# A change to a kernel

A Trainium2 kernel in raw Bass. Each change is traced through the code before it is run; then its result is given, and at the end why.

## The inputs

The reference program's inputs, by name, type and shape:

~~~text
L0_attn_x: float32 [4, 512, 256]
L0_attn_W_q: float32 [256, 256]
L0_attn_W_k: float32 [256, 256]
L0_attn_W_v: float32 [256, 256]
L0_attn_W_o: float32 [256, 256]
L0_ffn_Wr: float32 [256, 12]
L0_ffn_br: float32 [12]
L0_ffn_w1: float32 [12, 256, 640]
L0_ffn_b1: float32 [12, 640]
L0_ffn_w2: float32 [12, 640, 256]
L0_ffn_b2: float32 [12, 256]
L0_ffn_Wp1: float32 [256, 128]
L0_ffn_bp1: float32 [128]
L0_ffn_Wp2: float32 [128, 1]
L0_ffn_bp2: float32 [1]
L1_attn_kv_k: float32 [32, 128, 256]
L1_attn_kv_v: float32 [32, 128, 256]
L1_attn_Wq: float32 [256, 256]
L1_attn_Wo: float32 [256, 256]
L1_ffn_gate_w: float32 [8, 256]
L1_ffn_w_gate: float32 [8, 256, 176]
L1_ffn_w_up: float32 [8, 256, 176]
L1_ffn_w_down: float32 [8, 176, 256]
L1_ffn_shgate_w: float32 [256]
L1_ffn_shw_gate: float32 [256, 352]
L1_ffn_shw_up: float32 [256, 352]
L1_ffn_shw_down: float32 [352, 256]
~~~

## The kernel

This version passes the check below. Parts that the changes do not touch are left out, as marked.

~~~python
from contextlib import ExitStack
import concourse.bass as bass
from concourse import mybir
F32 = mybir.dt.float32
F32R = mybir.dt.float32r
BF16 = mybir.dt.bfloat16
U32 = mybir.dt.uint32
I32 = mybir.dt.int32
ACT = mybir.ActivationFunctionType
ALU = mybir.AluOpType
X = mybir.AxisListType.X
P = 128
D = 256
KD = D // P
NB = 4
S = 512
NT = NB * S // P
TB = S // P
EPS = 1e-5
E0, TOP0, I0 = 12, 3, 640
NI = I0 // P
HEADS, DH = 16, 16
KEYS = 4096
NKT = KEYS // P
HG = 4
NG = HEADS // HG
PARTS = 3
SIDE = 6
ROWS = SIDE * DH + PARTS
Q_PART = [0, 1, 2, 0, 1, 0]
K_PART = [0, 0, 0, 1, 1, 2]
VC = DH + 1
E1, TOP1, H1, HS1 = 8, 2, 176, 352
W1C = E1 * H1 + HS1
NSL = W1C // HS1
ND = -(-W1C // P)
DR = W1C - (ND - 1) * P
def build(nc, a, out):
    with ExitStack() as ctx:
        l2 = ctx.enter_context(ExitStack())
        def sb(name, shape, dt=F32, stack=ctx, side=None):
            return stack.enter_context(nc.sbuf_tensor(name, shape, dt, side=side))
        def sem(name):
            return ctx.enter_context(nc.semaphore(name))
        ps = ctx.enter_context(nc.psum_tensor("banks", [P, 8, 512], F32))
        kparts = nc.dram_tensor("key_parts", [PARTS, D, KEYS], BF16, kind="Internal").ap()
        qparts = nc.dram_tensor("query_parts", [PARTS, D, NB * S], BF16, kind="Internal").ap()
        x = sb("x", [P, NT, D])
        ident = sb("ident", [P, P])
        xn = sb("xn", [P, TB, D])
        xnT = sb("xnT", [P, KD, S])
# ... lines 52 to 59 left out
        step = sem("vector_step")
        def sems(names):
            return [sem(n) for n in names.split()]
        def clear(*used):
            with nc.Block() as block:
                @block.gpsimd
                def _(pool):
                    for s in used:
                        pool.sem_clear(s)
        class Chain:
            def __init__(self, dve):
                self.dve, self.n = dve, 0
            def __call__(self, ins):
                ins.then_inc(step, 1)
                self.n += 1
            def wait(self):
                self.dve.wait_ge(step, self.n)
        def f32(t):
            return t.bitcast(F32)
        class Lane:
            def __init__(self, tag, bank, xn, xnT, stack):
                self.bank, self.xn, self.xnT = bank, xn, xnT
                self.stats = sb("stats" + tag, [P, TB, 6], F32, stack)
                self.meanvar = sb("meanvar" + tag, [P, TB, 2], F32, stack)
                self.vareps = sb("vareps" + tag, [P, TB], F32, stack)
# ... lines 85 to 91 stand in the diff
            for t in range(TB):
# ... lines 93 to 104 stand in the diff
        def norm_scalar(act, n, L):
            act.wait_ge(L.turned, n + 1)
            for k in range(KD):
                nc.scalar.copy(L.xnT[:, k, :], ps[:, L.bank + k, :]).then_inc(L.taken, 1)
        def norm_tensor(pe, n, L):
            for t in range(TB):
                pe.wait_ge(L.norm_done, TB * n + t + 1)
                for k in range(KD):
                    last = nc.tensor.transpose(ps[:, L.bank + k, t * P:(t + 1) * P], L.xn[:, t, k * P:(k + 1) * P], ident[:])
            last.then_inc(L.turned, 1)
        main = Lane("", 0, xn, xnT, ctx)
        def choice_buffers(stack, nt):
            shapes = dict(z=[nt, E0], ez=[nt, E0], zmax=[nt], zsum=[nt], zrec=[nt], probs=[nt, E0], top=[nt, 8], topi=[nt, 8],
# ... lines 118 to 143 stand in the diff
            ch(nc.vector.tensor_copy(topf[:, 0:nt], topi[:, 0:nt]))
            ch.wait()
            for k in range(ntop):
                ch(nc.vector.tensor_tensor(hit[:, k, 0:nt, 0:ne], iota[:, 0:ne].unsqueeze(1).to_broadcast([P, nt, ne]),
                                           topf[:, 0:nt, k:k + 1].to_broadcast([P, nt, ne]), ALU.is_equal))
        with ExitStack() as l0:
# ... lines 150 to 171 left out
            def split_expert(eng, ops, i, done, before):
# ... lines 173 to 175 left out
                ops.tensor_tensor(w1l[i][:], w1f[:], f32(w1h[i][:]), ALU.subtract).then_inc(done, 1)
                ops.tensor_tensor(w2l[i][:], w2f[:], f32(w2h[i][:]), ALU.subtract).then_inc(done, 1)
            first_split = sem("first_split")
            with nc.Block() as block:
# ... lines 180 to 195 left out
                def _(pool):
                    nc.gpsimd.memset(ident[:], 0.0).then_inc(setup_done, 1)
                    pool.wait_ge(setup_done, 1)
                    nc.gpsimd.affine_select(out=ident[:], in_=ident[:], compare_op=ALU.not_equal, fill=1.0, base=0,
                                            pattern=[[-1, P]], channel_multiplier=1).then_inc(setup_done, 1)
# ... lines 201 to 209 left out
            with ExitStack() as at:
# ... lines 211 to 229 left out
                with nc.Fori(0, NB // 2) as b2i:
                    def rows_of(c):
                        return lambda t: x[:, bass.ds(2 * TB * b2i + TB * c + t, 1), :].rearrange("p o d -> p (o d)")
                    with nc.Block() as block:
# ... lines 234 to 351 left out
                        def _(dve):
# ... lines 353 to 371 left out
                            for c, L in enumerate(lanes):
                                rows = rows_of(c)
# ... lines 374 to 386 left out
                    clear(*[s for L in lanes for s in L.norm_sems + L.attn_sems])
            with ExitStack() as ex:
                hf = sb("hf", [P, 2, S], F32, ex)
                hh, hl = ([sb(f"h{n}{i}", [P, NI, S], F32R, ex) for i in range(2)] for n in "hl")
# ... lines 391 to 402 left out
                second_in, chosen_ready, z_ready, ez_ready, count_mm, cw_done, cw_turned, cw_taken, bias_mm = sems(
                    "second_in chosen_ready z_ready ez_ready count_mm cw_done cw_turned cw_taken bias_mm")
                with nc.Block() as block:
# ... lines 406 to 410 left out
                    def _(pe):
# ... lines 412 to 421 left out
                        for t in range(NT):
                            mm = nc.tensor.matmul(ps[:, t // 2, (t % 2) * D:(t % 2 + 1) * D], cwT[:, t * P:(t + 1) * P], b2[:],
                                                  start=True, stop=True)
                            if t % 2:
                                mm.then_inc(bias_mm, 1)
# ... lines 427 to 433 stand in the diff
                        ch(nc.vector.tensor_reduce(tsum[:], etop[:], X, ALU.add))
                        ch.wait()
                        ch(nc.vector.reciprocal(trec[:], tsum[:]))
                        ch.wait()
                        ch(nc.vector.tensor_tensor(wtop[:], etop[:], trec[:].unsqueeze(2).to_broadcast([P, NT, TOP0]), ALU.mult))
                        ch.wait()
                        for k in range(TOP0):
                            ch(nc.vector.tensor_tensor(whit[:, k], hit[:, k], wtop[:, :, k:k + 1].to_broadcast([P, NT, E0]), ALU.mult))
                        ch.wait()
                        for c0, src in ((0, whit), (E0, hit)):
                            ch(nc.vector.tensor_tensor(src[:, 0], src[:, 0], src[:, 1], ALU.add))
                            ch.wait()
                            nc.vector.tensor_tensor(chosen[:, :, c0:c0 + E0], src[:, 0], src[:, 2], ALU.add).then_inc(chosen_ready, 1)
                        dve.wait_ge(count_mm, 1)
                        ch(nc.vector.tensor_scalar(cnt[:], ps[:, 0, E0:2 * E0], 1.0, None, ALU.max))
                        ch.wait()
                        ch(nc.vector.reciprocal(crec[:], cnt[:]))
                        ch.wait()
                        ch(nc.vector.tensor_tensor(we[:], crec[:], ps[:, 0, 0:E0], ALU.mult))
                        ch.wait()
                        nc.vector.tensor_tensor(cw[:], chosen[:, :, E0:2 * E0], we[:].unsqueeze(1).to_broadcast([P, NT, E0]),
                                                ALU.mult).then_inc(cw_done, 1)
# ... lines 456 to 459 left out
                    def _(act):
                        act.wait_ge(z_ready, 1)
                        nc.scalar.activation(ez[:], z[:], ACT.Exp).then_inc(ez_ready, 1)
                        act.wait_ge(z_ready, 2)
                        nc.scalar.activation(etop[:], dtop[:], ACT.Exp).then_inc(ez_ready, 1)
                        for c in range(4):
                            act.wait_ge(cw_turned, c + 1)
                            nc.scalar.copy(cwT[:, c * S:(c + 1) * S], ps[0:E0, 1 + c, :]).then_inc(cw_taken, 1)
# ... lines 468 to 471 left out
                weights_in, weights_split, hidden_mm, out_mm, relu_done, parts_done, high_done, sum_done, keys_in, keys_out, key_parts = \
                    pair_sems = sems("weights_in weights_split hidden_mm out_mm relu_done parts_done high_done sum_done "
                                     "keys_in keys_out key_parts")
                STEPS = 2 * NB
                def three(out, ah, al, bh, bl, first, last):
                    nc.tensor.matmul(out, ah, bh, start=first, stop=False)
                    nc.tensor.matmul(out, ah, bl, start=False, stop=False)
                    return nc.tensor.matmul(out, al, bh, start=False, stop=last)
# ... lines 480 to 640 left out
        with ExitStack() as l1:
# ... lines 642 to 815 left out
            wdf = sb("wdf", [P, ND, D], F32, l2, "right")
# ... lines 817 to 835 left out
            def run_scores(g, last):
# ... lines 837 to 840 left out
                with nc.Block() as block:
# ... lines 842 to 943 left out
                    def _(dve):
# ... lines 945 to 948 left out
                        def unit(kind, i, u):
                            nonlocal units
                            base = 3 + 2 * (units % 2)
# ... lines 952 to 957 left out
                            elif kind == "turn_max":
                                src = ps[0:HG * TB, base, 0:P]
                                if nth(i) > 1:
                                    dve.wait_ge(rows_in, 16 * PARTS * (nth(i) - 1))
                                for s in range(PARTS):
                                    part = nc.vector.tensor_copy(mrow[:, s, :], src)
                                    if s < PARTS - 1:
                                        ch(part)
                                        ch.wait()
# ... lines 967 to 970 left out
                                        else:
                                            ch(w)
                                            ch.wait()
                                        src = mres[:]
                                part.then_inc(rows_ready, 1)
                            else:
                                view = ps[:, base, :].rearrange("p (t h c) -> p t h c", t=TB, h=HG)
                                ch(nc.vector.reciprocal(orec[:], view[:, :, :, DH]))
                                ch.wait()
                                dst = acc[:, TB * i:TB * (i + 1), bass.ds(g * HG * DH, HG * DH)].rearrange(
# ... lines 981 to 1001 left out
            with nc.Fori(0, NG - 1) as g:
                run_scores(g, False)
                clear(step, v_loaded, *q_loaded, *maxima_sems, *group_sems)
# ... lines 1005 to 1032 stand in the diff
                        if first:
# ... lines 1034 to 1040 stand in the diff
                    @block.gpsimd
                    def _(pool):
                        if front:
# ... lines 1044 to 1105 stand in the diff
                            elif n in (2, 3):
                                for t in range(2 * (n - 2), 2 * (n - 2) + 2):
                                    for k in range(KD):
                                        mm = nc.tensor.matmul(ps[:, 7, (t % 2) * D:(t % 2 + 1) * D], aT[:, k, t * P:(t + 1) * P],
                                                              wot[:, k, :], start=(k == 0), stop=(k == KD - 1))
                            elif n in (4, 5):
# ... lines 1112 to 1323 stand in the diff
    import concourse.bacc as _bacc
    from concourse import mybir as _mybir
    from concourse.bass_utils import run_bass_kernel_spmd as _run
    n = {k: _np.asarray(v) for k, v in inputs.items()}
# ... lines 1328 to 1350 left out
~~~

## The check

Each version is built for the chip and then run in the instruction-level simulator with its race detector on. The run must end, and the outputs must be finite and agree with the reference within bounds. A version can fail by a data race, a semaphore race, a deadlock, NaN or inf, wrong values, a read of memory that it has not written, or a refusal by the build. The simulator fills memory that was never written with NaN and refuses most reads of bytes that still belong to an earlier tile. The race detector takes semaphore waits and drains, with what follows from them, as order. Queue order serves between TensorE's matmuls and transposes, except in the row-tile case below; on another engine it does not order a compute instruction's write after an earlier compute instruction's read, whatever the distance. It also counts as data races, when nothing orders them, two engines on one PSUM bank and 32-partition quadrant, reads included; two matmuls from different row tiles of one tiling mode into one bank and quadrant; and two Pool instructions in which different Q7 cores both read or both write the same 16 partitions, the cores being counted from each operand's start partition. A wait on an engine's compute instruction covers its earlier compute instructions. Most reads of SBUF or PSUM bytes last written under another tensor's name are refused, padding included.

## Change 1, to the kernel above

~~~diff
--- before.py
+++ after.py
@@ -85,7 +85,7 @@
                 self.rstd = sb("rstd" + tag, [P, TB], F32, stack)
                 self.stats_done, self.aggr_done, self.var_done, self.rstd_done, self.norm_done, self.turned, self.taken = self.norm_sems = (
                     [sem(n + tag) for n in ("ln_stats", "ln_aggr", "ln_var", "ln_rstd", "ln_norm", "ln_turned", "ln_taken")])
-        def norm_vector(dve, n, rows, L):
+        def norm_stats(dve, n, rows, L):
             for t in range(TB):
                 nc.vector.bn_stats(L.stats[:, t, :], rows(t)).then_inc(L.stats_done, 1)
             dve.wait_ge(L.stats_done, TB * (n + 1))
@@ -93,12 +93,16 @@
                 nc.vector.bn_aggr(L.meanvar[:, t, :], L.stats[:, t, :]).then_inc(L.aggr_done, 1)
             dve.wait_ge(L.aggr_done, TB * (n + 1))
             nc.vector.tensor_scalar(L.vareps[:], L.meanvar[:, :, 1], EPS, None, ALU.add).then_inc(L.var_done, 1)
+        def norm_apply(dve, n, rows, L):
             dve.wait_ge(L.rstd_done, n + 1)
             if n:
                 dve.wait_ge(L.turned, n)
             for t in range(TB):
                 nc.vector.tensor_scalar(L.xn[:, t, :], rows(t), L.meanvar[:, t, 0:1], L.rstd[:, t:t + 1],
                                         ALU.subtract, ALU.mult).then_inc(L.norm_done, 1)
+        def norm_vector(dve, n, rows, L):
+            norm_stats(dve, n, rows, L)
+            norm_apply(dve, n, rows, L)
         def norm_pool(pool, n, L):
             pool.wait_ge(L.var_done, n + 1)
             nc.gpsimd.tensor_tensor(L.rstd[:], L.vareps[:], mhalf[:], ALU.pow).then_inc(L.rstd_done, 1)
@@ -118,26 +122,26 @@
                           topf=[nt, 8], dtop=[nt, TOP0], etop=[nt, TOP0], tsum=[nt], trec=[nt], wtop=[nt, TOP0],
                           hit=[TOP0, nt, E0], whit=[TOP0, nt, E0])
             return [sb(f"{n}_{nt}", [P] + sh, U32 if n == "topi" else F32, stack) for n, sh in shapes.items()]
-        def choose(dve, ch, nt, ne, ntop, z_ready, ez_ready):
-            def tiles(t):
-                return t[:, 0:nt, 0:ne]
-            def spread(t):
-                return t[:, 0:nt].unsqueeze(2).to_broadcast([P, nt, ne])
+        def spread(t, nt, ne):
+            return t[:, 0:nt].unsqueeze(2).to_broadcast([P, nt, ne])
+        def choose_start(ch, nt, ne, z_ready):
             if ch.n:
                 ch.wait()
-            ch(nc.vector.tensor_reduce(zmax[:, 0:nt], tiles(z), X, ALU.max))
+            ch(nc.vector.tensor_reduce(zmax[:, 0:nt], z[:, 0:nt, 0:ne], X, ALU.max))
             ch.wait()
-            nc.vector.tensor_tensor(tiles(z), tiles(z), spread(zmax), ALU.subtract).then_inc(z_ready, 1)
+            nc.vector.tensor_tensor(z[:, 0:nt, 0:ne], z[:, 0:nt, 0:ne], spread(zmax, nt, ne), ALU.subtract).then_inc(z_ready, 1)
+        def choose_top(dve, ch, nt, ne, ez_ready):
             dve.wait_ge(ez_ready, 1)
-            ch(nc.vector.tensor_reduce(zsum[:, 0:nt], tiles(ez), X, ALU.add))
+            ch(nc.vector.tensor_reduce(zsum[:, 0:nt], ez[:, 0:nt, 0:ne], X, ALU.add))
             ch.wait()
             ch(nc.vector.reciprocal(zrec[:, 0:nt], zsum[:, 0:nt]))
             ch.wait()
-            ch(nc.vector.tensor_tensor(tiles(probs), tiles(ez), spread(zrec), ALU.mult))
+            ch(nc.vector.tensor_tensor(probs[:, 0:nt, 0:ne], ez[:, 0:nt, 0:ne], spread(zrec, nt, ne), ALU.mult))
             ch.wait()
             for i in range(nt):
                 ch(nc.vector.max(top[:, i, :], probs[:, i, 0:ne]))
             ch.wait()
+        def choose_hits(ch, nt, ne, ntop):
             for i in range(nt):
                 ch(nc.vector.max_index(topi[:, i, :], top[:, i, :], probs[:, i, 0:ne]))
             ch.wait()
@@ -427,7 +431,9 @@
                     @block.vector
                     def _(dve):
                         ch = Chain(dve)
-                        choose(dve, ch, NT, E0, TOP0, z_ready, ez_ready)
+                        choose_start(ch, NT, E0, z_ready)
+                        choose_top(dve, ch, NT, E0, ez_ready)
+                        choose_hits(ch, NT, E0, TOP0)
                         nc.vector.tensor_tensor(dtop[:], top[:, :, 0:TOP0], top[:, :, 0:1].to_broadcast([P, NT, TOP0]),
                                                 ALU.subtract).then_inc(z_ready, 1)
                         dve.wait_ge(ez_ready, 2)
@@ -1005,28 +1011,34 @@
             run_scores(NG - 1, True)
             clear(step)
         with ExitStack() as l3:
+            CR = PARTS * (E1 + 1)
             wgate = sb("wgate", [P, KD, E1 + 1], F32, l3)
             (z, ez, zmax, zsum, zrec, probs, top, topi, topf, dtop, etop, tsum, trec, wtop, hit, whit) = choice_buffers(l3, TB)
             wgh, wgl, wuh, wul = (sb(n, [P, KD, W1C], F32R, l3) for n in ("wgh", "wgl", "wuh", "wul"))
             wdh, wdl = (sb(n, [P, ND, D], F32R, l3) for n in ("wdh", "wdl"))
             xh2, xl2 = ([sb(f"x{n}2{i}", [P, KD, S], F32R, l3) for i in range(2)] for n in "hl")
-            comb = [sb(f"comb{i}", [P, TB, E1 + 1], F32, l3) for i in range(2)]
+            combT = [sb(f"combT{i}", [CR, S], BF16, l3) for i in range(2)]
+            owner = sb("owner", [CR, W1C], BF16, l3)
+            comb = sb("comb", [P, TB, E1 + 1], F32, l3)
+            cparts = sb("cparts", [P, TB, E1 + 1, PARTS], BF16, l3)
+            cpartsf = sb("cpartsf", [P, TB, CR], F32, l3)
             ab = sb("ab", [P, TB, D], F32, l3)
             aT = sb("aT", [P, KD, S], F32, l3)
             zs = sb("zs", [P, TB], F32, l3)
             ezs = sb("ezs", [P, TB], F32, l3)
-            NTB = -(-ND // 4)
-            gate_in, wd_split, stored = sems("gate_in wd_split stored")
-            (f_turned, f_taken, f_res, gate_mm, h_turned, down_mm, silu_done, gated_done, low_done, ab_done, x_moved, y_done,
-             high_taken, last_row_free, z_ready1, ez_ready1) = trip_sems = sems(
-                "front_turned front_taken front_x gate_mm h_turned down_mm silu_done gated_done low_done ab_done x_moved y_done "
-                "high_taken last_row_free z_ready1 ez_ready1")
+            gate_in, wd_split, owner_set = sems("gate_in wd_split owner_set")
+            (front_mm, front_taken, front_x, ab_done, z_ready1, ez_ready1, moved, gate_mm, bcast_mm, silu_done, m1_done, m2_done,
+             high_done, low_done, down_mm, y_done, stored, cparts_done, yT_done, y_mm) = trip_sems = sems(
+                "front_mm front_taken front_x ab_done z_ready1 ez_ready1 moved gate_mm bcast_mm silu_done m1_done m2_done "
+                "high_taken low_taken down_mm y_done stored cparts_done yT_done y_mm")
+            RING = 3
+            PE_FRONT = {0: 0, 1: 1, 2: 2, 3: 3, 6: 4, 7: 5, 8: 6, 12: 7}
             def trip(b, ffn, front, first):
                 nb = b + 1
                 rows_n = lambda t: x[:, bass.ds(TB * nb + t, 1), :].rearrange("p o d -> p (o d)")
-                rows_b = lambda t: x[:, bass.ds(TB * b + t, 1), :].rearrange("p o d -> p (o d)")
                 if first:
                     rows_n = lambda t: x[:, t, :]
+                height = lambda c: P if c < ND - 1 else DR
                 with nc.Block() as block:
                     @block.sync
                     def _(sp):
@@ -1034,7 +1046,7 @@
                             sp.dma_start(wgate[:], a["gateT"].rearrange("(k p) e -> p k e", p=P)).then_inc(gate_in, 16)
                             sp.wait_ge(gate_in, 16)
                         if ffn:
-                            sp.wait_ge(y_done, TB)
+                            sp.wait_ge(y_done, 4)
                             sp.dma_start(out.rearrange("(t p) d -> p t d", p=P)[:, bass.ds(TB * b, TB), :], yout[:]
                                          ).then_inc(stored, 16)
                             sp.wait_ge(stored, 16)
@@ -1044,62 +1056,65 @@
                             src = acc[:, 0:TB, :] if first else acc[:, bass.ds(TB * nb, TB), :]
                             nc.gpsimd.tensor_copy(ab[:], src).then_inc(ab_done, 1)
                             norm_pool(pool, 0, main)
-                            if first:
-                                nc.gpsimd.tensor_copy(wdh[:, 0:ND - 1], wdf[:, 0:ND - 1]).then_inc(wd_split, 1)
-                                pool.wait_ge(wd_split, 1)
-                                nc.gpsimd.tensor_copy(wdh[0:DR, ND - 1], wdf[0:DR, ND - 1]).then_inc(wd_split, 1)
-                                pool.wait_ge(wd_split, 2)
-                                nc.gpsimd.tensor_tensor(wdl[:, 0:ND - 1], wdf[:, 0:ND - 1], f32(wdh[:, 0:ND - 1]),
-                                                        ALU.subtract).then_inc(wd_split, 1)
-                                pool.wait_ge(wd_split, 3)
-                                nc.gpsimd.tensor_tensor(wdl[0:DR, ND - 1], wdf[0:DR, ND - 1], f32(wdh[0:DR, ND - 1]),
-                                                        ALU.subtract)
+                        if first:
+                            routed = owner[:, 0:E1 * H1].rearrange("r (e h) -> r e h", e=E1)
+                            nc.gpsimd.memset(owner[:], 1.0).then_inc(owner_set, 1)
+                            pool.wait_ge(owner_set, 1)
+                            nc.gpsimd.affine_select(out=routed, in_=routed, compare_op=ALU.is_ge, fill=0.0, base=0,
+                                                    pattern=[[-PARTS, E1], [0, H1]], channel_multiplier=1).then_inc(owner_set, 1)
+                            nc.gpsimd.affine_select(out=owner[:, E1 * H1:W1C], in_=owner[:, E1 * H1:W1C], compare_op=ALU.is_ge,
+                                                    fill=0.0, base=-PARTS * E1, pattern=[[0, HS1]],
+                                                    channel_multiplier=1).then_inc(owner_set, 1)
+                            pool.wait_ge(owner_set, 3)
+                            nc.gpsimd.affine_select(out=routed, in_=routed, compare_op=ALU.is_ge, fill=0.0, base=PARTS - 1,
+                                                    pattern=[[PARTS, E1], [0, H1]], channel_multiplier=-1).then_inc(owner_set, 1)
+                            pool.wait_ge(wd_split, 2)
+                            nc.gpsimd.tensor_tensor(wdl[:, 0:ND - 1], wdf[:, 0:ND - 1], f32(wdh[:, 0:ND - 1]), ALU.subtract)
+                            nc.gpsimd.tensor_tensor(wdl[0:DR, ND - 1], wdf[0:DR, ND - 1], f32(wdh[0:DR, ND - 1]), ALU.subtract)
                     @block.tensor
                     def _(pe):
                         def three(out_, ah, al, bh, bl, begin, end):
                             nc.tensor.matmul(out_, ah, bh, start=begin, stop=False)
                             nc.tensor.matmul(out_, ah, bl, start=False, stop=False)
                             return nc.tensor.matmul(out_, al, bh, start=False, stop=end)
-                        def gate_up(i):
-                            if i == 0:
-                                pe.wait_ge(x_moved, 2)
-                            for s in range(NSL):
-                                n = NSL * i + s
-                                if n >= 2:
-                                    pe.wait_ge(gated_done, n - 1)
-                                for wh, wl, bank in ((wgh, wgl, 0), (wuh, wul, 1)):
-                                    for k in range(KD):
-                                        tok, col = slice(i * P, (i + 1) * P), slice(s * HS1, (s + 1) * HS1)
-                                        mm = three(ps[:, 2 * (n % 2) + bank, 0:HS1], xh2[0][:, k, tok], xl2[0][:, k, tok],
-                                                   wh[:, k, col], wl[:, k, col], k == 0, k == KD - 1)
+                        def gate_up(c):
+                            r = height(c)
+                            if c >= 2:
+                                pe.wait_ge(m1_done, c - 1)
+                            for wh, wl, bank in ((wgh, wgl, 0), (wuh, wul, 2)):
+                                for k in range(KD):
+                                    col = slice(c * P, c * P + r)
+                                    mm = three(ps[0:r, bank + c % 2, :], wh[:, k, col], wl[:, k, col], xh2[0][:, k, :],
+                                               xl2[0][:, k, :], k == 0, k == KD - 1)
                                 mm.then_inc(gate_mm, 1)
-                        def turn(i):
-                            pe.wait_ge(gated_done, NSL * (i + 1))
-                            for q in range(NTB):
-                                n = NTB * i + q
-                                if n >= 2:
-                                    pe.wait_ge(low_done, n - 1)
-                                for c in range(4 * q, min(ND, 4 * q + 4)):
-                                    r = P if c < ND - 1 else DR
-                                    mm = nc.tensor.transpose(ps[0:r, 4 + n % 2, (c % 4) * P:(c % 4 + 1) * P],
-                                                             h[:, i % 2, c * P:c * P + r], ident[:])
-                                mm.then_inc(h_turned, 1)
-                        def down(i):
-                            pe.wait_ge(low_done, NTB * (i + 1))
-                            if i:
-                                pe.wait_ge(y_done, i)
-                            for c in range(ND):
-                                r = P if c < ND - 1 else DR
-                                mm = three(ps[:, 6, 0:D], hTh[0:r, i % 2, c, :], hTl[0:r, i % 2, c, :], wdh[0:r, c, :],
-                                           wdl[0:r, c, :], c == 0, c == ND - 1)
+                        def weights(c):
+                            if c:
+                                pe.wait_ge(m2_done, c)
+                            nc.tensor.matmul(ps[0:height(c), 4, :], owner[:, c * P:c * P + height(c)], combT[0][:],
+                                             start=True, stop=True).then_inc(bcast_mm, 1)
+                        def down(c):
+                            r = height(c)
+                            pe.wait_ge(low_done, c + 1)
+                            for m in range(KD):
+                                mm = three(ps[:, 5 + m, :], wdh[0:r, c, m * P:(m + 1) * P], wdl[0:r, c, m * P:(m + 1) * P],
+                                           hh[0:r, c % RING, :], hl[0:r, c % RING, :], c == 0, c == ND - 1)
                             mm.then_inc(down_mm, 1)
+                        def turn_back():
+                            pe.wait_ge(m1_done, ND)
+                            for m in range(KD):
+                                pe.wait_ge(yT_done, m + 1)
+                                for t in range(TB):
+                                    mm = nc.tensor.transpose(ps[:, 2 * m + t // 2, (t % 2) * P:(t % 2 + 1) * P],
+                                                             yT[:, m, t * P:(t + 1) * P], ident[:])
+                                    if t % 2:
+                                        mm.then_inc(y_mm, 1)
                         def front_step(n):
-                            if not front:
-                                return
                             if n == 0:
                                 pe.wait_ge(ab_done, 1)
+                            elif n == 7:
+                                pe.wait_ge(cparts_done, 1)
                             else:
-                                pe.wait_ge(f_taken, n)
+                                pe.wait_ge(front_taken, n)
                             if n in (0, 1):
                                 for t in range(TB):
                                     mm = nc.tensor.transpose(ps[:, 7, t * P:(t + 1) * P], ab[:, t, n * P:(n + 1) * P], ident[:])
@@ -1112,212 +1127,208 @@
                                 pe.wait_ge(main.norm_done, TB)
                                 for t in range(TB):
                                     mm = nc.tensor.transpose(ps[:, 7, t * P:(t + 1) * P], xn[:, t, (n - 4) * P:(n - 3) * P], ident[:])
-                            else:
+                            elif n == 6:
                                 if first:
                                     pe.wait_ge(gate_in, 16)
                                 for t in range(TB):
                                     for k in range(KD):
                                         mm = nc.tensor.matmul(ps[:, 7, t * 16:t * 16 + E1 + 1], xnT[:, k, t * P:(t + 1) * P],
                                                               wgate[:, k, :], start=(k == 0), stop=(k == KD - 1))
-                            mm.then_inc(f_turned, 1)
+                            else:
+                                for t in range(TB):
+                                    mm = nc.tensor.transpose(ps[0:CR, 7, t * P:(t + 1) * P], cpartsf[:, t, :], ident[:])
+                            mm.then_inc(front_mm, 1)
                         if not ffn:
-                            for n in range(7):
+                            for n in range(8):
                                 front_step(n)
                             return
-                        gate_up(0)
-                        front_step(0)
-                        gate_up(1)
-                        front_step(1)
-                        turn(0)
-                        down(0)
-                        front_step(2)
-                        gate_up(2)
-                        front_step(3)
-                        turn(1)
-                        down(1)
-                        gate_up(3)
-                        front_step(4)
-                        turn(2)
-                        front_step(5)
-                        down(2)
-                        front_step(6)
-                        turn(3)
-                        down(3)
+                        pe.wait_ge(moved, 3)
+                        for c in range(ND):
+                            gate_up(c)
+                            weights(c)
+                            if front and c in PE_FRONT:
+                                front_step(PE_FRONT[c])
+                            if c >= 2:
+                                down(c - 2)
+                        down(ND - 2)
+                        down(ND - 1)
+                        turn_back()
                     @block.scalar
                     def _(act):
-                        def silu(i):
-                            for s in range(NSL):
-                                n = NSL * i + s
-                                act.wait_ge(gate_mm, n + 1)
-                                if n >= 2:
-                                    act.wait_ge(gated_done, n - 1)
-                                nc.scalar.activation(sg[:, n % 2, :], ps[:, 2 * (n % 2), 0:HS1], ACT.Silu).then_inc(silu_done, 1)
-                        def take(i):
-                            for q in range(NTB):
-                                n = NTB * i + q
-                                act.wait_ge(h_turned, n + 1)
-                                if i >= 2 and q == 0:
-                                    act.wait_ge(down_mm, i - 1)
-                                full = min(ND - 1, 4 * q + 4) - 4 * q
-                                cp = nc.scalar.copy(hTh[:, i % 2, 4 * q:4 * q + full, :], ps[:, 4 + n % 2, 0:full * P])
-                                if 4 * q + 4 >= ND:
-                                    cp.then_inc(last_row_free, 1)
-                                    cp = nc.scalar.copy(hTh[0:DR, i % 2, ND - 1, :], ps[0:DR, 4 + n % 2, full * P:(full + 1) * P])
-                                cp.then_inc(high_taken, 1)
-                        def front_take(n):
-                            if not front:
-                                return
-                            act.wait_ge(f_turned, n + 1)
-                            dst = (aT, aT, None, None, xnT, xnT)[n]
-                            nc.scalar.copy(dst[:, n % 2, :], ps[:, 7, :]).then_inc(f_taken, 1)
-                        if not ffn:
-                            front_take(0)
-                            front_take(1)
-                            front_take(4)
-                            front_take(5)
+                        def silu(c):
+                            act.wait_ge(gate_mm, 2 * c + 1)
+                            if c >= 2:
+                                act.wait_ge(m2_done, c - 1)
+                            r = height(c)
+                            nc.scalar.activation(sg[0:r, c % 2, :], ps[0:r, c % 2, :], ACT.Silu).then_inc(silu_done, 1)
+                        def high(c):
+                            act.wait_ge(m2_done, c + 1)
+                            if c >= RING:
+                                act.wait_ge(down_mm, c - RING + 1)
+                            r = height(c)
+                            nc.scalar.copy(hh[0:r, c % RING, :], hf[0:r, c % 2, :]).then_inc(high_done, 1)
+                        def take(n):
+                            act.wait_ge(front_mm, n + 1)
+                            dst = {0: aT, 1: aT, 4: xnT, 5: xnT}.get(n)
+                            if n == 7:
+                                nc.scalar.copy(combT[1][:], ps[0:CR, 7, :]).then_inc(front_taken, 1)
+                            else:
+                                nc.scalar.copy(dst[:, n % 2, :], ps[:, 7, :]).then_inc(front_taken, 1)
+                        def exps():
                             act.wait_ge(z_ready1, 1)
                             nc.scalar.activation(ez[:, 0:TB, 0:E1], z[:, 0:TB, 0:E1], ACT.Exp).then_inc(ez_ready1, 1)
                             nc.scalar.activation(ezs[:], zs[:], ACT.Exp, scale=-1.0).then_inc(ez_ready1, 1)
+                        if not ffn:
+                            take(0)
+                            take(1)
+                            nc.scalar.copy(wdh[:, 0:ND - 1], wdf[:, 0:ND - 1]).then_inc(wd_split, 1)
+                            nc.scalar.copy(wdh[0:DR, ND - 1], wdf[0:DR, ND - 1]).then_inc(wd_split, 1)
+                            nc.scalar.copy(wgh[:], wgf[:]).then_inc(wd_split, 1)
+                            nc.scalar.copy(wuh[:], wuf[:]).then_inc(wd_split, 1)
+                            take(4)
+                            take(5)
+                            exps()
+                            take(7)
                             return
-                        silu(0)
-                        front_take(0)
-                        silu(1)
-                        front_take(1)
-                        take(0)
-                        silu(2)
-                        take(1)
-                        silu(3)
-                        front_take(4)
-                        take(2)
-                        front_take(5)
-                        if front:
-                            act.wait_ge(z_ready1, 1)
-                            nc.scalar.activation(ez[:, 0:TB, 0:E1], z[:, 0:TB, 0:E1], ACT.Exp).then_inc(ez_ready1, 1)
-                            nc.scalar.activation(ezs[:], zs[:], ACT.Exp, scale=-1.0).then_inc(ez_ready1, 1)
-                        take(3)
+                        nc.scalar.copy(xl2[0][:], f32(xl2[1][:])).then_inc(moved, 1)
+                        for c in range(ND):
+                            silu(c)
+                            if c:
+                                high(c - 1)
+                            n = PE_FRONT.get(c)
+                            if front and n in (0, 1, 4, 5, 7):
+                                take(n)
+                            if front and n == 6:
+                                exps()
+                        high(ND - 1)
+                        act.wait_ge(down_mm, ND)
+                        nc.scalar.copy(yT[:, 0, :], ps[:, 5, :]).then_inc(yT_done, 1)
                     @block.vector
                     def _(dve):
                         ch = Chain(dve)
-                        def gated(i):
-                            if i >= 2:
-                                dve.wait_ge(h_turned, NTB * (i - 1))
-                            for s in range(NSL):
-                                n = NSL * i + s
-                                dve.wait_ge(silu_done, n + 1)
-                                parts = 2 if s < NSL - 1 else 1
-                                w = HS1 // parts
-                                for e in range(parts):
-                                    ins = nc.vector.scalar_tensor_tensor(
-                                        out=h[:, i % 2, s * HS1 + e * w:s * HS1 + (e + 1) * w],
-                                        in0=sg[:, n % 2, e * w:(e + 1) * w], scalar=comb[0][:, i, 2 * s + e:2 * s + e + 1],
-                                        in1=ps[:, 2 * (n % 2) + 1, e * w:(e + 1) * w], op0=ALU.mult, op1=ALU.mult)
-                                ins.then_inc(gated_done, 1)
-                        def low(i):
-                            for q in range(NTB):
-                                n = NTB * i + q
-                                dve.wait_ge(high_taken, n + 1)
-                                if i >= 2 and q == 0:
-                                    dve.wait_ge(down_mm, i - 1)
-                                full = min(ND - 1, 4 * q + 4) - 4 * q
-                                if 4 * q + 4 >= ND:
-                                    dve.wait_ge(last_row_free, i + 1)
-                                    nc.vector.tensor_tensor(hTl[0:DR, i % 2, ND - 1, :], ps[0:DR, 4 + n % 2, full * P:(full + 1) * P],
-                                                            f32(hTh[0:DR, i % 2, ND - 1, :]), ALU.subtract)
-                                nc.vector.tensor_tensor(hTl[:, i % 2, 4 * q:4 * q + full, :].rearrange("p c t -> p (c t)"),
-                                                        ps[:, 4 + n % 2, 0:full * P],
-                                                        f32(hTh[:, i % 2, 4 * q:4 * q + full, :]).rearrange("p c t -> p (c t)"),
-                                                        ALU.subtract).then_inc(low_done, 1)
-                        def result(i):
-                            dve.wait_ge(down_mm, i + 1)
-                            nc.vector.tensor_tensor(yout[:, i, :], rows_b(i), ps[:, 6, 0:D], ALU.add).then_inc(y_done, 1)
+                        def gated(c):
+                            r = height(c)
+                            dve.wait_ge(silu_done, c + 1)
+                            dve.wait_ge(gate_mm, 2 * c + 2)
+                            nc.vector.tensor_tensor(sg[0:r, c % 2, :], sg[0:r, c % 2, :], ps[0:r, 2 + c % 2, :], ALU.mult).then_inc(m1_done, 1)
+                            dve.wait_ge(m1_done, c + 1)
+                            dve.wait_ge(bcast_mm, c + 1)
+                            if c >= 2:
+                                dve.wait_ge(low_done, c - 1)
+                            nc.vector.tensor_tensor(hf[0:r, c % 2, :], sg[0:r, c % 2, :], ps[0:r, 4, :], ALU.mult).then_inc(m2_done, 1)
+                        def low(c):
+                            r = height(c)
+                            dve.wait_ge(high_done, c + 1)
+                            nc.vector.tensor_tensor(hl[0:r, c % RING, :], hf[0:r, c % 2, :], f32(hh[0:r, c % RING, :]),
+                                                    ALU.subtract).then_inc(low_done, 1)
                         def add_projection(n):
-                            if not front:
-                                return
-                            dve.wait_ge(f_turned, n + 1)
+                            dve.wait_ge(front_mm, n + 1)
                             for t in range(2 * (n - 2), 2 * (n - 2) + 2):
                                 w = nc.vector.tensor_tensor(rows_n(t), rows_n(t), ps[:, 7, (t % 2) * D:(t % 2 + 1) * D], ALU.add)
                                 if t % 2 == 0:
-                                    w.then_inc(f_res, 1)
-                            w.then_inc(f_taken, 1)
-                        def norm_next():
-                            if not front:
-                                return
-                            dve.wait_ge(f_res, 2)
-                            dve.wait_ge(f_taken, 4)
-                            norm_vector(dve, 0, rows_n, main)
+                                    w.then_inc(front_x, 1)
+                            w.then_inc(front_taken, 1)
+                        def next_stats():
+                            dve.wait_ge(front_x, 2)
+                            dve.wait_ge(front_taken, 4)
+                            norm_stats(dve, 0, rows_n, main)
                         def next_parts():
-                            if not front:
-                                return
-                            dve.wait_ge(f_taken, 6)
+                            dve.wait_ge(front_taken, 6)
                             ch(nc.vector.tensor_copy(xh2[1][:], xnT[:]))
                             ch.wait()
                             ch(nc.vector.tensor_tensor(xl2[1][:], xnT[:], f32(xh2[1][:]), ALU.subtract))
-                        def route():
-                            if not front:
-                                return
-                            dve.wait_ge(f_turned, 7)
+                        def route_start():
+                            dve.wait_ge(front_mm, 7)
                             lg = ps[:, 7, 0:TB * 16].rearrange("p (i e) -> p i e", e=16)
                             ch(nc.vector.tensor_copy(zs[:], lg[:, :, E1]))
-                            ch(nc.vector.tensor_copy(z[:, 0:TB, 0:E1], lg[:, :, 0:E1]))
-                            choose(dve, ch, TB, E1, TOP1, z_ready1, ez_ready1)
-                            ch(nc.vector.tensor_tensor(tsum[:, 0:TB], top[:, 0:TB, 0], top[:, 0:TB, 1], ALU.add))
+                            nc.vector.tensor_copy(z[:, 0:TB, 0:E1], lg[:, :, 0:E1]).then_inc(front_taken, 1)
+                            dve.wait_ge(front_taken, 7)
+                            choose_start(ch, TB, E1, z_ready1)
+                        def combine():
+                            ch(nc.vector.tensor_tensor(tsum[:], top[:, :, 0], top[:, :, 1], ALU.add))
                             ch.wait()
-                            ch(nc.vector.reciprocal(trec[:, 0:TB], tsum[:, 0:TB]))
+                            ch(nc.vector.reciprocal(trec[:], tsum[:]))
                             ch.wait()
-                            ch(nc.vector.tensor_tensor(wtop[:, 0:TB, 0:TOP1], top[:, 0:TB, 0:TOP1],
-                                                       trec[:, 0:TB].unsqueeze(2).to_broadcast([P, TB, TOP1]), ALU.mult))
+                            ch(nc.vector.tensor_tensor(wtop[:, :, 0:TOP1], top[:, :, 0:TOP1], spread(trec, TB, TOP1), ALU.mult))
                             ch.wait()
                             for k in range(TOP1):
-                                ch(nc.vector.tensor_tensor(whit[:, k, 0:TB, 0:E1], hit[:, k, 0:TB, 0:E1],
-                                                           wtop[:, 0:TB, k:k + 1].to_broadcast([P, TB, E1]), ALU.mult))
+                                ch(nc.vector.tensor_tensor(whit[:, k, :, 0:E1], hit[:, k, :, 0:E1],
+                                                           wtop[:, :, k:k + 1].to_broadcast([P, TB, E1]), ALU.mult))
                             ch.wait()
-                            ch(nc.vector.tensor_tensor(comb[1][:, :, 0:E1], whit[:, 0, 0:TB, 0:E1], whit[:, 1, 0:TB, 0:E1], ALU.add))
+                            ch(nc.vector.tensor_tensor(comb[:, :, 0:E1], whit[:, 0, :, 0:E1], whit[:, 1, :, 0:E1], ALU.add))
                             dve.wait_ge(ez_ready1, 2)
                             ch(nc.vector.tensor_scalar(ezs[:], ezs[:], 1.0, None, ALU.add))
                             ch.wait()
-                            ch(nc.vector.reciprocal(comb[1][:, :, E1], ezs[:]))
+                            ch(nc.vector.reciprocal(comb[:, :, E1], ezs[:]))
+                        def combine_parts():
+                            for s in range(PARTS):
+                                ch.wait()
+                                ch(nc.vector.tensor_copy(cparts[:, :, :, s], comb[:]))
+                                ch.wait()
+                                if s < PARTS - 1:
+                                    ch(nc.vector.tensor_tensor(comb[:], comb[:], cparts[:, :, :, s], ALU.subtract))
+                            nc.vector.tensor_copy(cpartsf[:], cparts[:].rearrange("p t e s -> p t (e s)")).then_inc(cparts_done, 1)
                         if not ffn:
                             add_projection(2)
                             add_projection(3)
-                            norm_next()
-                            for hi, lo, src in ((wgh, wgl, wgf), (wuh, wul, wuf)):
-                                ch(nc.vector.tensor_copy(hi[:], src[:]))
-                                ch.wait()
-                                ch(nc.vector.tensor_tensor(lo[:], src[:], f32(hi[:]), ALU.subtract))
+                            next_stats()
+                            norm_apply(dve, 0, rows_n, main)
                             next_parts()
-                            route()
+                            route_start()
+                            choose_top(dve, ch, TB, E1, ez_ready1)
+                            choose_hits(ch, TB, E1, TOP1)
+                            combine()
+                            combine_parts()
+                            for n, (hi, lo, src) in enumerate(((wgh, wgl, wgf), (wuh, wul, wuf))):
+                                dve.wait_ge(wd_split, 3 + n)
+                                nc.vector.tensor_tensor(lo[:], src[:], f32(hi[:]), ALU.subtract)
                             return
-                        nc.vector.tensor_copy(xh2[0][:], f32(xh2[1][:])).then_inc(x_moved, 1)
-                        nc.vector.tensor_copy(xl2[0][:], f32(xl2[1][:])).then_inc(x_moved, 1)
-                        ch(nc.vector.tensor_copy(comb[0][:], comb[1][:]))
-                        ch.wait()
-                        gated(0)
-                        gated(1)
-                        low(0)
-                        add_projection(2)
-                        result(0)
-                        gated(2)
-                        add_projection(3)
-                        low(1)
-                        norm_next()
-                        result(1)
-                        gated(3)
-                        low(2)
-                        next_parts()
-                        result(2)
-                        route()
-                        low(3)
-                        result(3)
+                        nc.vector.tensor_copy(xh2[0][:], f32(xh2[1][:])).then_inc(moved, 1)
+                        nc.vector.tensor_copy(combT[0][:], combT[1][:]).then_inc(moved, 1)
+                        for c in range(ND):
+                            gated(c)
+                            if c:
+                                low(c - 1)
+                            if front:
+                                if c == 2:
+                                    add_projection(2)
+                                elif c == 3:
+                                    add_projection(3)
+                                    next_stats()
+                                elif c == 4:
+                                    norm_apply(dve, 0, rows_n, main)
+                                elif c == 7:
+                                    next_parts()
+                                elif c == 8:
+                                    route_start()
+                                elif c == 9:
+                                    choose_top(dve, ch, TB, E1, ez_ready1)
+                                elif c == 10:
+                                    choose_hits(ch, TB, E1, TOP1)
+                                    combine()
+                                elif c == 11:
+                                    combine_parts()
+                        low(ND - 1)
+                        dve.wait_ge(down_mm, ND)
+                        nc.vector.tensor_copy(yT[:, 1, :], ps[:, 6, :]).then_inc(yT_done, 1)
+                        for m in range(KD):
+                            for q in range(2):
+                                dve.wait_ge(y_mm, 2 * m + q + 1)
+                                nc.vector.tensor_tensor(yout[:, 2 * q:2 * q + 2, m * P:(m + 1) * P],
+                                                        x[:, bass.ds(TB * b + 2 * q, 2), m * P:(m + 1) * P],
+                                                        ps[:, 2 * m + q, 0:2 * P].rearrange("p (t d) -> p t d", t=2),
+                                                        ALU.add).then_inc(y_done, 1)
             trip(-1, False, True, True)
-            clear(step, stored, *trip_sems, *main.norm_sems)
+            clear(step, *trip_sems, *main.norm_sems)
             l2.close()
-            sg = sb("sg", [P, 2, HS1], F32, l3)
-            h = sb("h", [P, 2, W1C], F32, l3)
-            hTh, hTl = (sb(n, [P, 2, ND, P], F32R, l3) for n in ("hTh", "hTl"))
+            sg = sb("sg", [P, 2, S], F32, l3)
+            hf = sb("hf1", [P, 2, S], F32, l3)
+            hh, hl = (sb(n, [P, RING, S], F32R, l3) for n in ("hh", "hl"))
+            yT = sb("yT", [P, KD, S], F32, l3)
             yout = sb("yout", [P, TB, D], F32, l3)
             with nc.Fori(0, NB - 1) as b:
                 trip(b, True, True, False)
-                clear(step, stored, *trip_sems, *main.norm_sems)
+                clear(step, *trip_sems, *main.norm_sems)
             trip(NB - 1, True, False, False)
 def kernel(**inputs):
     import numpy as _np
~~~

### Trace

1. Hunks in order, with KD=2, TB=4, S=512, W1C=8·176+352=1760, ND=14, DR=96.
 - Norm: `norm_vector` is split into `norm_stats` and `norm_apply`.
 - Router: `choose` becomes `choose_start`, `choose_top`, `choose_hits`, and the first router calls all three.
 - Buffers: `combT` [27,512] BF16 twice, `owner` [27,1760] BF16, `cparts`, `cpartsf` and one `comb`. New semaphores; `stored` joins `trip_sems`.
 - SP waits `y_done` 4. Pool builds `owner` and `wdl`.
 - PE: the product is transposed. Gate uses banks 0-1, up 2-3, broadcast 4, down 5-6, front 7, then `turn_back`.
 - ACT: `silu`, `high`, `take`, `exps`, the `wdh`/`wgh`/`wuh` copies, `yT[:, 0]`.
 - DVE: `gated`, `low`, the router, `yT[:, 1]`, the final sum.
 - After `l2.close()`: new `sg`, `hf`, `hh`, `hl`, `yT`.

2. Norm and router splits. The same instructions remain in the same sequence. `choose_start` waits on the chain for `zs`, and `dve.wait_ge(front_taken, 7)` covers the copy into `z`. Nothing is lost.

3. Space. Added beside `l2`: combT 2048 + owner 3520 + comb 144 + cparts 216 + cpartsf 432 = 6360 bytes, less two old combs (288), so 6072. Lines 52 to 59 and parts of `l2` are left out, so no total can be formed. After `l2.close()`: 4096 (sg) + 4096 (hf) + 12288 (hh, hl) + 4096 (yT) + 4096 (yout) = 28672, less than the old `h`, `hTh`, `hTl` alone (42752).

4. `owner` on Pool. The memset covers 27×1760 and is waited for. The first select keeps p−3e ≥ 0; the shared columns keep p−24 ≥ 0. After `wait_ge(owner_set, 3)` the last select keeps 2−p+3e ≥ 0. Expert e therefore owns rows 3e..3e+2, and column 8 owns rows 24..26. The operands start at partition 0, so the Q7 cores agree. `cparts` flattened by `(e s)` gives the same row 3e+s.

5. Weight splits. ACT alone increments `wd_split`, four times. Pool waits 2 before reading `wdh`; DVE waits 3 and 4 for `wgh` and `wuh`. One engine supplies the increments in order, and each count matches its producer.

6. Front counts. `front_taken`: ACT 0 and 1 give 2, DVE projections give 4, ACT 4 and 5 give 6, the `z` copy 7, `take(7)` 8. Can a DVE increment stand in for an ACT one? `take(4)` waits `front_mm` 5, and PE issues that step after `front_taken` 4. Each increment is gated by the one before. Step 7 waits `cparts_done`, later on DVE than the bank 7 read of `route_start`, so bank 7 is free.

7. Combine. `comb` is copied to BF16, waited for, reduced, and waited for again, for s=0,1,2. `cpartsf` is F32 like `ident`; the transpose output is 27 partitions of bank 7. ACT writes `combT[1]` before the block ends.

8. The moves. `moved` receives one ACT and two DVE increments, and PE does `pe.wait_ge(moved, 3)`, which needs all of them whatever their order. The later overwrites of `xh2[1]`, `xl2[1]` (DVE, c=7) and `combT[1]` (ACT, c=12) come after waits on `gate_mm`, which PE issues after `moved` 3.

9. Chunk pipeline.
 - c=0: `gate_up` gives `gate_mm` 2; silu waits 1, DVE waits 2. m1 writes `sg`, `wait_ge(m1_done, 1)`, then m2 reads bank 4 after `bcast_mm` 1.
 - c=2: PE waits `m1_done` 1, so banks 0 and 2 were read by silu(0) and m1(0). silu(2) waits `m2_done` 1 before reusing `sg`. m2(2) waits `low_done` 1 before reusing `hf` slot 0, and low(0) followed high(0).
 - c=7: weights waits `m2_done` 7 before refilling bank 4. high(6) waits `down_mm` 4, so down(3) has released slot 0 of `hh`; low(6) writes `hl` behind `high_done` 7.
 - c=13: height 96. The operands are `wdh[0:96, 13, ...]` and `hh[0:96, 1, :]`, both written.
 Each DVE product has one PSUM input. The down groups stay open in banks 5 and 6, and no other matmul starts a group there.

10. Deadlock? At c=8 ACT blocks in `exps` on `z_ready1`, having already issued silu(8) and high(7). DVE then reaches `route_start`, whose `front_mm` 7 is issued by PE after weights(8), needing only m2(7). At c=12 PE waits `cparts_done`, issued by DVE at c=11, which needs PE only through c=11. down(13) needs low(13), which needs high(13), which needs `down_mm` 11. No cycle appears.

11. Tail, banks. `pe.wait_ge(m1_done, ND)` frees banks 0 to 3: silu and m1 have read them all. The transposes write banks 2m + t//2, and DVE waits `y_mm` 2m+q+1 before reading bank 2m+q. Those counts come from PE alone.

12. Tail, `yT`. Which engine produces each half? ACT: `act.wait_ge(down_mm, ND)` then `nc.scalar.copy(yT[:, 0, :], ps[:, 5, :]).then_inc(yT_done, 1)`. DVE: `dve.wait_ge(down_mm, ND)` then `nc.vector.tensor_copy(yT[:, 1, :], ps[:, 6, :]).then_inc(yT_done, 1)`. Both are released by the same `down_mm` 14, with nothing between them.
 PE, for m=0, does `pe.wait_ge(yT_done, 0 + 1)` and transposes `yT[:, 0, ...]`. Is value 1 tied to ACT? If DVE finishes first, `yT_done` is 1 while ACT may still be writing the half that PE reads. DVE waits for no ACT instruction after high(13), so no line fixes the order. The Trainium skill's big-picture page says that engines run in parallel and synchronise only through semaphores.
 The m=1 wait for 2 needs both increments and is sound. The m=0 wait can be met by either of two unordered increments. It occurs in every trip with `ffn`, first in the `Fori` body.

13. Stores. SP waits `y_done` 4, which DVE alone raises four times, then waits `stored` 16 before the block ends. Clearing `stored` afterwards is ordered.

14. Weighing. Slots, banks, `moved` and the front chain close. The one fault found is `yT_done`: two engines increment it, and PE's wait for 1 is meant for ACT's increment only. The ambiguity exists on every schedule. The consequence is an unordered read of `yT[:, 0]`, so a data-race report is the nearby alternative, but the defect is the wait itself. The forecast is a semaphore race in the first `ffn` trip.

Verdict before the run: it fails with a semaphore race (chance of passing: 4 in 100).

### Result

The version failed with a semaphore race.

~~~text
SemaphoreRace: PE (I-13703) waits for semaphore $234 yT_done >= 1, which can be met by DVE (I-14055) (incremented it to 1) and also by Activation (I-13808) (incremented it to 2): on hardware the wait may pass after either.
~~~

## Trying a fix

Step 12 found this fault. PE (I-13703) is the m=0 wait for `yT_done` >= 1, semaphore $234; DVE (I-14055) is the `yT[:, 1]` copy, which can make the count 1, and Activation (I-13808) is the `yT[:, 0]` copy, here making it 2.

~~~diff
--- before.py
+++ after.py
@@ -1103,5 +1103,5 @@
                             pe.wait_ge(m1_done, ND)
                             for m in range(KD):
-                                pe.wait_ge(yT_done, m + 1)
+                                pe.wait_ge(yT_done, KD)
                                 for t in range(TB):
                                     mm = nc.tensor.transpose(ps[:, 2 * m + t // 2, (t % 2) * P:(t % 2 + 1) * P],
~~~

`KD` is 2 and each trip with `ffn` makes exactly two increments, so the wait needs both copies in either order. Both copies wait only for `down_mm` 14, issued before `turn_back`, so no deadlock is added; the m=1 wait is unchanged in value. `moved` already waits for all its increments, and `front_taken` is chained. The remaining risk is a fault hidden behind this one: a bank, a later trip or the left-out lines. Chance of passing: 90 in 100.

The patched version passed the check.

The pass bears out the cause and shows no further fault on the check's terms; the patched version was not run on a chip. The patch cures the fault, since both halves are written before any transpose reads them. It gives up the overlap of the m=0 transposes with DVE's copy of `yT[:, 1]`. A separate semaphore for each half would keep that overlap, a variant not tried.

## Why change 1 failed

The rule comes from the message and the check: a wait that different unordered increments can meet is refused. A wait for the full count is exempt, because it needs both increments in either order.

Before the change there was no `yT`: DVE alone took the down product from bank 6 and alone raised `y_done`, so PE's `pe.wait_ge(y_done, i)` had a single source.

A chip could be harmed: PE could transpose old contents of `yT[:, 0]` and spoil the output; not run on a chip.

The trace in hindsight. Step 12 decided it: it set both increments beside the wait for 1 and found no order between ACT's copy and DVE's.

Step 10 is false in one phrase. It says that `front_mm` 7 is issued after weights(8), "needing only m2(7)". `front_step(6)` also does `pe.wait_ge(front_taken, n)` with n=6, met by `take(5)`, which ACT issues at c=7, before `exps`. The conclusion of no cycle survives.

Step 7 is also loose. It has `comb` reduced for s=0, 1 and 2, but the subtraction stands under `if s < PARTS - 1`, so it runs for s=0 and 1 only. Its conclusion is not affected.

Step 3 formed no space total because lines are left out; that the version was built and simulated settles the space. The trace named no second fault.

To carry over. When a change splits a result between two engines that raise one semaphore, check every wait below the full count: it is safe where each increment that it does not count is ordered after the wait, or after the increments that it counts. Where an increment has neither order and the increments are equal, as here, only the full count of that semaphore shows that a particular half is written.
